# A change to a kernel

A Trainium2 kernel in raw Bass. Each change is traced through the code before it is run; then its result is given, and at the end why.

## The inputs

From the reference program:

~~~python
kernel_name = 'mk_gnn_ffn_d1_gnn_r8_351ed9'
~~~

The reference program's inputs, by name, type and shape:

~~~text
x: float32 [6250, 256]
src: int32 [206250]
dst: int32 [206250]
L0_gnn_W: float32 [4, 256, 64]
L0_gnn_a_src: float32 [4, 64]
L0_gnn_a_dst: float32 [4, 64]
L0_ffn_gate_w: float32 [256, 16]
L0_ffn_gate_b: float32 [16]
L0_ffn_w1: float32 [16, 256, 512]
L0_ffn_b1: float32 [16, 512]
L0_ffn_w2: float32 [16, 512, 256]
L0_ffn_b2: float32 [16, 256]
L0_ffn_gamma: float32 [256]
L0_ffn_beta: float32 [256]
~~~

## The kernel

This version passes the check below. Parts that the changes do not touch are left out, as marked.

~~~python
import math
from contextlib import ExitStack
import concourse.bass as bass
from concourse import mybir
F32 = mybir.dt.float32
I32 = mybir.dt.int32
BF16 = mybir.dt.bfloat16
ALU = mybir.AluOpType
ACT = mybir.ActivationFunctionType
AX = mybir.AxisListType
P = 128
G = 4
# ... lines 13 to 24 left out
RMAX = bass.bass_isa.ReduceOp.max
# ... lines 26 to 29 left out
SOON = AHEAD + 1
SLACK = 4
HAND_ROWS = (4, 3)
# ... lines 33 to 38 stand in the diff
    counted = rounds is None
    if counted:
        rounds = (count - head - tail) // unroll
    def peeled(i):
        for stage, lag in stages:
            if 0 <= i - lag and (not counted or i - lag < count):
                stage(i - lag, (i - lag) % unroll, (i - lag) // unroll)
    for i in range(head):
        peeled(i)
    if callable(rounds):
        rounds = rounds()
    with eng.Fori(0, rounds) as r:
        for u in range(unroll):
            for stage, lag in stages:
                at = head + u - lag
                stage(r * unroll + at, at % unroll, r + at // unroll)
    if counted:
        for i in range(head + rounds * unroll, count + last):
            peeled(i)
        return
    for i in range(last):
        for stage, lag in stages:
            if i < lag:
                at = head + i - lag
                stage(rounds * unroll + at, at % unroll, rounds + at // unroll)
# ... lines 64 to 72 left out
def early(item, depth):
    return isinstance(item, int) and item < depth
def gnn_moe_kernel(nc, E, x, x_turned, src_cols, dst_cols, dst_flat, dst_last, W, a_src, a_dst, gate_w, gate_b, w1, b1, w2, b2, gamma, beta, out):
    N, D = out.shape
    HEADS, DH = a_src.shape
    EXPERTS, _, F = w1.shape
    TOP = 2
    NT = -(-N // P)
    REST = N - (NT - 1) * P
    KD = D // P
    FC = F // P
    ROW = D + HEADS
# ... lines 85 to 89 left out
    FULL = E // (G * P)
    VISITS = FULL + NT
# ... lines 92 to 95 left out
    DR, NA = 4, AHEAD_TILES
    HEAD = (NA * P * TOP - EXPERTS * (P - 1)) // P // DR * DR
    MOST = (N * TOP + EXPERTS * (P - 1)) // P
    TILES = HEAD + -(-(MOST - HEAD) // DR) * DR
# ... lines 100 to 106 left out
    norm_rows = nc.dram_tensor("norm_rows", [NT * P, D], F32).ap()
    pair_rows = nc.dram_tensor("pair_rows", [(TOP * NT + TILES) * P, D], F32).ap()
    whole = ExitStack()
    def sem(name):
        return nc.alloc_semaphore(name=name)
    def sb(ctx, name, shape, dt=F32):
        return ctx.enter_context(nc.sbuf_tensor(name, shape, dt))
    def ps(ctx, name, shape=(P, 512)):
        return ctx.enter_context(nc.psum_tensor(name, list(shape), F32))
    def over(ap, shape):
        return ap.to_broadcast(shape)
    with whole:
# ... lines 119 to 123 left out
        slot_ends = sb(whole, "slot_ends", [P, TILES, 2], I32)
        tile_word = sb(whole, "tile_word", [1, TILES], I32)
        run_table = sb(whole, "run_table", [1, 2, 2 * EXPERTS], I32)
# ... lines 127 to 164 left out
        def bulk_rstd(step, stats, at, ready, kept=None):
# ... lines 166 to 173 left out
        def stepper(eng, semaphore, base=0):
            count = [0]
            def step(instruction):
                count[0] += 1
                instruction.then_inc(semaphore, 1)
                eng.wait_ge(semaphore, base + count[0])
            return step
        apart = sem("apart")
# ... lines 182 to 201 left out
        with ExitStack() as ctx:
# ... lines 203 to 230 left out
            block = ctx.enter_context(nc.Block())
# ... lines 232 to 234 left out
            def _(sp):
                sp.dma_start(wcat[:, :, 0:D], W).then_inc(a_w, 16)
                def load_rows(part):
# ... lines 238 to 240 left out
                    else:
                        for i, landed in enumerate(a_piece):
                            piece = slice(i * PIECE, (i + 1) * PIECE)
                            sp.dma_start(xs[:, piece, :], x[:, piece, :]).then_inc(landed, 16)
# ... lines 245 to 258 left out
                for t in range(NT):
                    sp.wait_ge(a_z, t + 1)
                    sp.dma_start(z_table[t * P:(t + 1) * P, :], z_out[:, t % ZR, 0:ROW]).then_inc(a_store[t % ZR], 16)
# ... lines 262 to 280 left out
            def _(act):
# ... lines 282 to 297 left out
                def copy_z(t, s, r):
# ... lines 299 to 305 left out
                    nc.scalar.activation(z_out[:, s % ZR, :], psZ[s % 4][:, 0:D + 2 * HEADS], ACT.Copy,
                                         scale=rstd[:, bass.ds(t, 1)]).then_inc(a_z, 1)
                pipeline(act, NT, PART, PART, [(next_root, 0), (copy_z, 0), (zero_sums, 0)], tail=PART + 1)
            @block.gpsimd
            def _(pool):
# ... lines 311 to 328 left out
                def arrive(part):
                    pool.wait_ge(a_x[part], 16)
                    pool.sem_inc(a_arrived, 1)
                def arrive_turned(pieces):
                    for i in pieces:
                        pool.wait_ge(a_xT[i], 16)
                        pool.sem_inc(a_turned, 1)
                for landed in a_piece[1:]:
                    pool.wait_ge(landed, 16)
# ... lines 338 to 353 left out
            def _(dve):
# ... lines 355 to 372 left out
                def tile_stats(t, s, r):
                    nc.vector.bn_stats(stats[:, bass.ds(t, 1), :].rearrange("p o s -> p (o s)"),
                                       xs[:, bass.ds(t, 1), :].rearrange("p o c -> p (o c)")).then_inc(a_stats, 1)
# ... lines 376 to 417 left out
                def aside(t, s, r):
# ... lines 419 to 427 left out
                    if t == TABLES + 3:
# ... lines 429 to 434 left out
                        nc.vector.tensor_scalar(below[:, 0, 0:VISITS], iota_w[:, 0:VISITS], thr[:, 2:3], None, ALU.is_ge).then_inc(a_ge, 1)
# ... lines 436 to 480 left out
            def _(pe):
# ... lines 482 to 486 left out
                def aside(t, s, r):
                    if not isinstance(t, int):
                        return
                    if t == TABLES + 2:
                        pe.wait_ge(a_b1, 16)
                        nc.tensor.transpose(psW[:, 0:EXPERTS * FC], b1_sb[:, :], ident[0:EXPERTS * FC, 0:EXPERTS * FC]).then_inc(a_b1_ps, 1)
# ... lines 493 to 495 left out
                    if t == TABLES + 4:
                        pe.wait_ge(a_ge, 2)
                        nc.tensor.matmul(psA[1][:, 0:VISITS], ones[0:NT, :], below[0:NT, 0, 0:VISITS], start=True, stop=True).then_inc(a_cnt, 1)
                        nc.tensor.matmul(psA[2][:, 0:GROUPS], ones[0:NT, :], below[0:NT, 1, 0:GROUPS], start=True, stop=True).then_inc(a_cnt, 1)
                        nc.tensor.matmul(psA[0][:, 0:1], ones[0:NT, :], thr[0:NT, 4:5], start=True, stop=True).then_inc(a_cnt, 1)
                def project(t, s, r):
                    if early(t, 1):
                        pe.wait_ge(a_centred, KD)
# ... lines 504 to 518 left out
        b_over = sem("b_over"); b_go = sem("b_go")
# ... lines 520 to 526 left out
        b_astep = sem("b_astep"); b_asquare = sem("b_asquare"); b_ahot = sem("b_ahot")
        b_msg = sem("b_msg"); b_sum = sem("b_sum"); b_acc = sem("b_acc"); b_es = sem("b_es")
        b_fstep = sem("b_fstep"); b_reset = sem("b_reset"); b_rden = sem("b_rden"); b_scaled = sem("b_scaled"); b_added = sem("b_added")
        b_stats = sem("b_stats"); b_var = sem("b_var")
        b_root = sem("b_root"); b_ready = sem("b_ready"); b_xn = sem("b_xn"); b_xT_ps = sem("b_xT_ps"); b_xT = sem("b_xT")
        b_log_ps = sem("b_log_ps"); b_log = sem("b_log"); b_saved = [sem(f"b_saved{i}") for i in range(2)]
# ... lines 533 to 547 left out
        XN = 2
# ... lines 549 to 555 left out
        assert sorted(one.num for one in PER_PASS) == list(range(b_pstep.num, b_saved[-1].num + 1))
# ... lines 557 to 574 left out
        assert NA in [tiles.stop for tiles in CHOSEN]
# ... lines 576 to 581 left out
        A_LIST = A_PAST + 8 * PIECES + 7
        A_STEPS = A_LIST + TOP * NA + 2
# ... lines 584 to 591 left out
        with ExitStack() as ctx:
# ... lines 593 to 619 left out
            xn = sb(ctx, "xnb", [P, XN, D])
            xnT = sb(ctx, "xnTb", [P, XN, D])
            taken_a = sb(ctx, "taken_a", [P, EXPERTS, NA], BF16)
            cum_a = sb(ctx, "cum_a", [P, 1 + EXPERTS * NA], BF16)
            upto = sb(ctx, "upto", [P, 1 + EXPERTS])
            before_a, through_a = (cum_a[:, lo:lo + EXPERTS * NA].rearrange("p (e t) -> p e t", e=EXPERTS) for lo in range(2))
            small_i = sb(ctx, "small_i", [P, 2, EXPERTS], I32)
            own_a = sb(ctx, "own_a", [P, 2, EXPERTS, PIECE_TILES])
            slot_ai = sb(ctx, "slot_ai", [P, 2, TOP, NA], I32)
            low_a = sb(ctx, "low_a", [P, 3, P])
            high_a = sb(ctx, "high_a", [P, 3, CA + EXPERTS])
            parts_a = sb(ctx, "parts_a", [P, 2, TOP, NA])
            slot_a = parts_a[:, 0, :, :]
            HI, LO = range(2)
            def aside_of(s):
                return psM[s % 2][:, ROW:2 * D]
            END, HAS, TURN, COUNT, FIRST, LIMIT, LEFT, BASE, BEYOND, NTH = range(10)
# ... lines 637 to 645 stand in the diff
                        return sum(G - (h in BY_HAND) for h in range(s, upto, RING))
                    def relay(g, s, r):
                        sp.wait_ge(b_landed[s], 16 * (k * gathered(s, GROUPS) + gathered(s, g + 1)))
# ... lines 649 to 651 left out
                    def load_pair(g, at):
                        sp.dma_start(dst_bc[:, 2 * at:2 * at + 2, :].rearrange("p o f -> p (o f)"),
                                     over(dst_rows[bass.ds(g * (G * P), 2 * G * P)].unsqueeze(0), [P, 2 * G * P])).then_inc(b_dst[at], 16)
                    def replace_pair(g, at):
                        done = sp.value_load(group_free[:, g + 1 - ROWS + RING:g + 2 - ROWS + RING], min_val=1, max_val=VISITS)
# ... lines 657 to 661 left out
                    def fetch_row(m, p):
                        chunk = HAND_GROUPS[m] * G + G - 1
                        row = sp.value_load(src_idx[p:p + 1, chunk:chunk + 1]).with_bounds(min_val=0, max_val=NT * P - 1)
                        sp.dma_start(side[p:p + 1, m % 2, :], z_table[bass.ds(row, 1), :]).then_inc(b_side[m % 2], 16)
# ... lines 666 to 691 left out
                    for done, total in ((b_group, GROUPS), (b_rows, PAIRS), (b_S, VISITS), (b_ST, VISITS), (b_dest, VISITS), (b_estep, 4 * VISITS),
                                        (b_arg, VISITS), (b_p, VISITS), (b_msg, VISITS + 1), (b_sum, VISITS), (b_acc, VISITS), (b_es, VISITS),
                                        (b_astep, A_STEPS), (b_asquare, TOP * NA), (b_ahot, TOP * NA), (b_fstep, FIN_STEPS), (b_reset, NT), (b_rden, NB), (b_scaled, NT), (b_added, NT), (b_stats, NT), (b_var, len(SPANS)),
                                        (b_root, len(SPANS)), (b_ready, len(SPANS)), (b_xn, NT), (b_xT_ps, NT), (b_xT, NT), (b_log_ps, NT), (b_log, NT),
                                        *((b_saved[i], 16 * len(range(i, NT, XN))) for i in range(XN)), (b_pstep, PASS_STEPS), (b_nodes, 1)):
                        sp.wait_ge(done, total)
                    sp.wait_ge(b_over, 4 * k + 4)
                    sp.sem_inc(apart, 1)
                    sp.sem_clear(range(b_pstep.num, b_saved[-1].num + 1))
                    sp.sem_inc(b_go, 1)
            @block.gpsimd
# ... lines 703 to 708 stand in the diff
                        pool.sem_inc(apart, 1)
                        for c in range(G - 1 if g in BY_HAND else G):
                            at = src_idx[:, g * G + c:g * G + c + 1]
                            nc.gpsimd.indirect_dma_start(ring[:, s, c, :], None, z_table,
                                                         bass.IndirectOffsetOnAxis(ap=at, axis=0)).then_inc(b_landed[s], 16)
# ... lines 714 to 721 stand in the diff
                step(nc.vector.tensor_copy(nodes[:, :, 0:HEADS], esed[:, :, HEADS:SH]))
                step(nc.vector.tensor_copy(passes_left[:, 0:1], npass_i[:, :]))
# ... lines 724 to 729 stand in the diff
                        made[0] += 1
                        instruction.then_inc(b_pstep, 1)
                        dve.wait_ge(b_pstep, made[0])
                    den = acc[:, :, D:ROW]
# ... lines 734 to 750 left out
                    dve.sem_inc(apart, 1)
                    def make_ST(v, s, r):
# ... lines 753 to 760 left out
                        nc.vector.tensor_scalar(ST[:, s % MR, :], dst_bc[:, bass.ds(slot, 1), :].rearrange("p o f -> p (o f)"), iota_p[:, 0:1], None, ALU.is_equal).then_inc(b_ST, 1)
# ... lines 762 to 767 left out
                    def e_sum(v, s, r):
                        dve.wait_ge(b_dest, min(v + BANKED - s % BANKED, VISITS))
# ... lines 770 to 807 left out
                    def finish(i):
                        for n, tiles in enumerate(BATCHES):
                            at = slice(tiles.start, tiles.stop)
                            if i == CLOSES[n]:
                                dve.wait_ge(b_acc, DUE[tiles.stop - 1])
# ... lines 813 to 815 left out
                        if i + 1 in WEIGHED:
                            t, _ = WEIGHED[i + 1]
                            dve.wait_ge(b_scaled, t + 1)
# ... lines 819 to 821 left out
                        for p, batches in enumerate(SPANS):
# ... lines 823 to 827 left out
                            if i == ADDED[batches[-1]] + 2:
# ... lines 829 to 832 left out
                                dve.sem_inc(b_ready, 1)
                        if i - 2 in NORMED:
                            t, _ = NORMED[i - 2]
                            dve.wait_ge(b_log_ps, t + 1)
                            nc.vector.tensor_tensor(logits[:, t - CHOSEN_OF[t].start, :], psL, gate_row[:, :], ALU.add).then_inc(b_log, 1)
                        for lot in range(LOTS):
                            if i - 2 - lot in NORMED:
                                t, _ = NORMED[i - 2 - lot]
                                if t == CHOSEN_OF[t][-1]:
                                    dve.wait_ge(b_log, t + 1)
# ... lines 843 to 848 left out
                    def ahead(i):
# ... lines 850 to 852 left out
                        if i == AT:
# ... lines 854 to 858 left out
                            nc.vector.tensor_tensor(taken_a[:, :, :], *(hot[:, k, 0:NA, :].rearrange("p t e -> p e t") for k in range(TOP)), ALU.add).then_inc(b_astep, 1)
# ... lines 860 to 950 left out
                        if i == ON_TABLE:
                            in_turn()
                            nc.vector.tensor_scalar(slot_ends[:, 0:HEAD, 1], listed[:, 0:HEAD], -1.0, None, ALU.add).then_inc(b_astep, 1)
                            in_turn()
                            nc.vector.tensor_scalar(slot_ends[:, 0:HEAD, 0], slot_ends[:, 0:HEAD, 1], TOP.bit_length() - 1, None, ALU.arith_shift_right).then_inc(b_astep, 1)
                            assert early_steps[0] == A_STEPS
                    def take_aside(i, beside):
# ... lines 958 to 968 left out
                        if i == ON_RUN:
# ... lines 970 to 977 left out
                            nc.vector.tensor_copy(run_table[:, :, 0:EXPERTS],
                                                  beside[0:1, 2 * HEAD:2 * HEAD + 2 * EXPERTS].rearrange("p (a n) -> p a n", a=2)).then_inc(b_astep, 1)
# ... lines 980 to 995 left out
                    def accumulate(v, s, r):
                        if isinstance(v, int) and v + MSG_TO_ACC >= VISITS:
                            tile = dve.value_load(visit_tile[0:1, v:v + 1], min_val=0, max_val=NT - 1)
                        else:
                            tile = ((word[0] >> (RING.bit_length() - 1)) & (TILE_SPAN - 1)).with_bounds(min_val=0, max_val=NT - 1)
                        dve.wait_ge(b_sum, v + 1)
                        if not early(v, 1):
                            dve.wait_ge(b_acc, v)
                        dve.wait_ge(b_reset, min(v, NT - 1) + 1)
                        if v + SUMMED in WEIGHED:
                            dve.wait_ge(b_scaled, WEIGHED[v + SUMMED][0] + 1)
                        take_aside(v + SUMMED - 1, aside_of(s))
                        at = acc[:, bass.ds(tile, 1), :].rearrange("p o c -> p (o c)")
                        nc.vector.tensor_tensor(at, at, psM[s % 2][:, 0:ROW], ALU.add).then_inc(b_acc, 1)
                    written_out(VISITS, SR, [(e_sum, AHEAD), (look_up, AHEAD + 1), (e_add, AHEAD), (make_ST, 0), (e_lrelu, AHEAD),
                                                       (accumulate, AHEAD + 1 + MSG_TO_ACC), (e_shift, AHEAD), (one_hot, AHEAD + 1),
                                                       (e_clamp, AHEAD), (message, AHEAD + 1), (finish, None), (ahead, None)], steps=FINISH)
# ... lines 1013 to 1023 stand in the diff
                        if not early(v, 2):
                            act.wait_ge(b_msg, v)
                        nc.scalar.activation(psP[s % 2][:, G * HEADS:G * HEADS + G], dst_col[:, bass.ds(group * G, G)], ACT.Identity,
                                             bias=visit_base[:, v:v + 1])
                    def open_group(v, s, r):
                        group = act.value_load(visit_group[:, v:v + 1], min_val=0, max_val=GROUPS - 1)
# ... lines 1030 to 1032 left out
                        if not early(v, 4):
                            act.wait_ge(b_arg, v - 3)
                        nc.scalar.copy(es_edge[:, s % 4, :, :],
                                       ring[:, bass.ds(slot, 1), :, D:ROW].rearrange("p o g h -> p (o g) h")).then_inc(b_es, 1)
                    def exponent(v, s, r):
                        act.wait_ge(b_arg, v + 1)
                        if not early(v, MR):
                            act.wait_ge(b_sum, v - MR + 1)
                        nc.scalar.activation(msg[:, s % MR, :, D:ROW], earg[:, s % 4, 0, :].rearrange("p (g h) -> p g h", g=G),
                                             ACT.Exp)
                        nc.scalar.activation(psP[s % 2][:, 0:G * HEADS], earg[:, s % 4, 0, :], ACT.Exp).then_inc(b_p, 1)
                    def finish(i):
# ... lines 1045 to 1050 left out
                        if i in WEIGHED:
                            t, n = WEIGHED[i]
                            act.wait_ge(b_rden, n + 1)
                            act.wait_ge(b_acc, min(i - SUMMED, VISITS))
# ... lines 1055 to 1059 left out
                            last.then_inc(b_scaled, 1)
# ... lines 1061 to 1065 left out
                        if i in NORMED:
                            t, p = NORMED[i]
                            act.wait_ge(b_ready, p + 1)
                            if t >= XN:
                                act.wait_ge(b_xT_ps, t - XN + 1)
                                act.wait_ge(b_saved[t % XN], 16 * (t // XN))
                            nc.scalar.activation(xn[:, t % XN, :], xs[:, t, :], ACT.Identity, bias=shift[:, t:t + 1], scale=rstd[:, t:t + 1]).then_inc(b_xn, 1)
                        if i - 1 in NORMED:
                            t, _ = NORMED[i - 1]
                            act.wait_ge(b_xn, t + 1)
                            act.dma_start(norm_rows[t * P:(t + 1) * P, :], xn[:, t % XN, :]).then_inc(b_saved[t % XN], 16)
                        if i - 3 in NORMED:
                            t, _ = NORMED[i - 3]
                            act.wait_ge(b_xT_ps, t + 1)
                            if t >= XN:
                                act.wait_ge(b_log_ps, t - XN + 1)
                            nc.scalar.copy(xnT[:, t % XN, :], psT[:, 0:D]).then_inc(b_xT, 1)
                    def ahead(i):
                        u = i - 3 - ON_LISTS
                        if not 0 <= u < TOP * NA:
# ... lines 1086 to 1092 left out
                        nc.scalar.activation(low, iota_f[:, :], ACT.Square, bias=parts_a[:, LO, k, t:t + 1])
                        nc.scalar.activation(high, iota_f[:, 0:CA + EXPERTS], ACT.Square, bias=parts_a[:, HI, k, t:t + 1]).then_inc(b_asquare, 1)
                        act.wait_ge(b_asquare, u + 1)
# ... lines 1096 to 1107 stand in the diff
                        tile = pe.value_load(visit_tile[0:1, v:v + 1], min_val=0, max_val=NT - 1)
                        pe.wait_ge(b_ST, v + 1)
                        if s % BANKED == 0 and not early(v, SR):
                            pe.wait_ge(b_arg, v - SR + BANKED)
                        for c in range(G):
                            last = nc.tensor.matmul(dest_of(s)[:, c * THIRDS * SH:(c + 1) * THIRDS * SH], ST[:, s % MR, c * P:(c + 1) * P],
                                                    node_thirds[:, bass.ds(tile, 1), :, :].rearrange("p o k c -> p (o k c)"),
                                                    start=True, stop=True)
                        last.then_inc(b_dest, 1)
                    def aside(i, beside):
                        if i == ON_SMALL:
                            pe.wait_ge(b_astep, A_CUM)
                            nc.tensor.matmul(beside[:, 0:EXPERTS], ones_h[:, :], through_a[:, :, NA - 1], start=True, stop=True)
# ... lines 1121 to 1136 left out
                    def weigh(v, s, r):
                        pe.wait_ge(b_msg, v + 2)
                        pe.wait_ge(b_S, v + 1)
                        if not early(v, 2):
                            pe.wait_ge(b_acc, v - 1)
                        aside(v + SUMMED - 1, aside_of(s))
                        for c in range(G):
                            last = nc.tensor.matmul(psM[s % 2][:, 0:ROW], S[:, s % MR, c, :], msg[:, s % MR, c, :],
                                                    start=c == 0, stop=c == G - 1)
                        last.then_inc(b_sum, 1)
                    def finish(i):
                        if i in NORMED:
                            t, _ = NORMED[i]
                            pe.wait_ge(b_xT, t + 1)
                            for c in range(KD):
                                last = nc.tensor.matmul(psL, xnT[:, t % XN, c * P:(c + 1) * P], gate[:, c, :],
                                                        start=c == 0, stop=c == KD - 1)
                            last.then_inc(b_log_ps, 1)
                        if i + 1 in NORMED:
                            t, _ = NORMED[i + 1]
                            pe.wait_ge(b_xn, t + 1)
                            if t:
                                pe.wait_ge(b_log, t)
                            for c in range(KD):
# ... lines 1161 to 1183 stand in the diff
        R_SHARE = R_CUM + 3
        R_SMALL = R_SHARE + 18
        R_OWN = R_SMALL + 2 + 3
        R_TURN = R_OWN + 1
        AT_RANK, AT_RUNS, AT_MERGE, AT_LISTS = 7, 14, 18, 21
        assert AT_LISTS + NR + 2 <= HEAD - 2
        d_w1 = sem("d_w1"); d_b2 = [sem(f"d_b2{i}") for i in range(DR)]
        d_rows = [sem(f"d_rows{i}") for i in range(DR)]
# ... lines 1192 to 1202 stand in the diff
            hid = sb(ctx, "hid", [P, 2, FC, P])
            y_sb = sb(ctx, "y_sb", [P, DR, D])
            taken_r = sb(ctx, "taken_r", [P, NR, EXPERTS], BF16)
# ... lines 1206 to 1219 left out
            slot_ri = sb(ctx, "slot_ri", [P, 3, TOP, NR], I32)
            parts_r = sb(ctx, "parts_r", [P, 2, TOP, NR])
            low_r = sb(ctx, "low_r", [P, 2, TOP, P], BF16)
# ... lines 1223 to 1229 stand in the diff
            run_ps, sum_ps, table_ps = (psR[0:1, RUNS + lo:RUNS + hi] for lo, hi in ((0, LATE), (LATE, 2 * LATE), (2 * LATE, 2 * LATE + 2 * EXPERTS)))
            list_ps, merge_ps, turn_ps = psB[:, 0:2 * LATE], psB[:, 2 * LATE:3 * LATE], psB[0:EXPERTS, 3 * LATE:3 * LATE + P]
            assert RUNS + 2 * LATE + 2 * EXPERTS <= 2 * D and 3 * LATE + P <= 2 * D
            ALL, HAS, TURN, FIRST, COUNT, END, OFFSET, NTH = range(8)
            A_END, A_HAS, A_LEFT, A_NTH = 0, 1, 6, 9
            psX = [ps(ctx, f"psXd{i}") for i in range(2)]
            psH = [ps(ctx, f"psHd{i}") for i in range(2)]
# ... lines 1237 to 1248 stand in the diff
                    load_run(sp, e, n % WIN)
# ... lines 1250 to 1276 stand in the diff
                def transpose(j, s, r):
                    pe.wait_ge(d_rows[s], 16 * (r + 1))
                    if not early(j, 2):
                        pe.wait_ge(d_xT, j - 1)
                    for c in range(KD):
                        last = nc.tensor.transpose(psX[s % 2][:, c * P:(c + 1) * P], rows_sb[:, s, c * P:(c + 1) * P], ident[:, :])
                    last.then_inc(d_xT_ps, 1)
                def up(j, s, r):
                    pe.wait_ge(d_w1, j + 1)
                    pe.wait_ge(d_xT, j + 1)
                    if not early(j, 2):
                        pe.wait_ge(d_hid, j - 1)
                    for f in range(FC):
                        for c in range(KD):
                            last = nc.tensor.matmul(psH[s % 2][:, f * P:(f + 1) * P], w1_sb[:, s % 2, c, f * P:(f + 1) * P],
                                                    xT[:, s % 2, c, :], start=c == 0, stop=c == KD - 1)
# ... lines 1293 to 1303 left out
                def route(j, s, r):
                    if not isinstance(j, int) or j >= HEAD:
                        return
                    if j == AT_RANK:
                        pe.wait_ge(c_vstep, R_CUM)
                        nc.tensor.matmul(count_ps, ones_h[:, :], cum_r[:, NR, :], start=True, stop=True)
                        nc.tensor.matmul(rank_ps, strict_h[:, :], taken_r[:, :, :].rearrange("p t e -> p (t e)"), start=True, stop=False)
                        nc.tensor.matmul(rank_ps, ones_h[:, :], cum_r[:, 0:NR, :].rearrange("p t e -> p (t e)"), start=False, stop=True).then_inc(c_ps, 1)
                    if j == AT_RUNS:
                        pe.wait_ge(c_vstep, R_SMALL)
# ... lines 1314 to 1319 left out
                        nc.tensor.transpose(turn_ps, listed[:, CA:CA + EXPERTS], ident[:, :]).then_inc(c_ps, 1)
                    if j == AT_MERGE:
                        pe.wait_ge(c_vstep, R_TURN)
                        nc.tensor.matmul(merge_ps, left_r[:, :], first_r[:, :], start=True, stop=True).then_inc(c_ps, 1)
                    if 0 <= j + 1 - AT_LISTS < NR:
                        u = j + 1 - AT_LISTS
                        pe.wait_ge(c_hot, u + 1)
# ... lines 1327 to 1329 left out
                        last.then_inc(c_put, 1)
                pipeline(pe, None, DR, HEAD, [(transpose, 0), (up, 1), (down, 2), (route, 0)], rounds=lambda: load_rounds(pe))
            @block.scalar
            def _(act):
                def copy_w1(j, s, r):
# ... lines 1335 to 1337 left out
                    act.wait_ge(d_w, run * 32 + 32)
                    if not early(j, 2):
                        act.wait_ge(d_up, j - 1)
                    nc.scalar.copy(w1_sb[:, s % 2, :, :].rearrange("p c f -> p (c f)"),
                                   w_all[:, bass.ds(slot, 1), 0:KD * F].rearrange("p o f -> p (o f)")).then_inc(d_w1, 1)
                    if not early(j, DR):
                        act.wait_ge(d_y, j - DR + 2)
                    act.dma_start(b2_sb[:, s, :], over(b2[bass.ds(e, 1), :], [P, D])).then_inc(d_b2[s], 16)
                def relu(j, s, r):
                    e = act.value_load(tile_word[0:1, bass.ds(j, 1)], min_val=0, max_val=2 * EXPERTS * EXPERTS - 1) & (EXPERTS - 1)
                    act.wait_ge(d_up, j + 1)
                    if not early(j, 2):
                        act.wait_ge(d_down, j - 1)
                    for f in range(FC):
                        last = nc.scalar.activation(hid[:, s % 2, f, :], psH[s % 2][:, f * P:(f + 1) * P], ACT.Relu,
                                                    bias=b1T[:, bass.ds(e, 1), f:f + 1].rearrange("p o f -> p (o f)"))
                    last.then_inc(d_hid, 1)
                def gaps(j, s, r):
                    if isinstance(j, int) and j == 2:
                        act.wait_ge(c_vstep, R_GAP)
                        nc.scalar.activation(gap[:, 1, :], gap[:, 0, :], ACT.Exp).then_inc(c_exp, 1)
# ... lines 1359 to 1369 stand in the diff
                def copy_xT(j, s, r):
                    dve.wait_ge(d_xT_ps, j + 1)
                    if not early(j, 2):
                        dve.wait_ge(d_up, j - 1)
                    nc.vector.tensor_copy(xT[:, s % 2, :, :].rearrange("p c t -> p (c t)"), psX[s % 2][:, 0:D]).then_inc(d_xT, 1)
                def add_row(j, s, r):
                    dve.wait_ge(d_b2[s], 16 * (r + 1))
                    dve.wait_ge(d_xT_ps, j + 1)
                    nc.vector.tensor_tensor(b2_sb[:, s, :], b2_sb[:, s, :], rows_sb[:, s, :], ALU.add).then_inc(d_base, 1)
                def add_b2(j, s, r):
# ... lines 1380 to 1382 left out
                def add_beta(j, s, r):
                    if isinstance(j, int) and j < HEAD:
                        lo, hi = (NT * at // HEAD for at in (j, j + 1))
# ... lines 1386 to 1388 left out
                def step(instruction):
                    steps[0] += 1
                    instruction.then_inc(c_vstep, 1)
                    dve.wait_ge(c_vstep, steps[0])
                def route(j, s, r):
# ... lines 1394 to 1405 left out
                    if j == 9:
                        dve.wait_ge(c_exp, 1)
# ... lines 1408 to 1411 left out
                    if j == 11:
                        dve.wait_ge(c_ps, 1)
# ... lines 1414 to 1443 left out
                    if j == 17:
                        dve.wait_ge(c_ps, 2)
# ... lines 1446 to 1450 left out
                    if j == 18:
# ... lines 1452 to 1459 left out
                        ends, experts = run_table[:, 0, EXPERTS:2 * EXPERTS], run_table[:, 1, EXPERTS:2 * EXPERTS]
# ... lines 1461 to 1463 left out
                        dve.sem_inc(c_table, 1)
# ... lines 1465 to 1474 left out
                    if 0 <= j - AT_LISTS < NR:
                        u = j - AT_LISTS
                        if u >= 2:
                            dve.wait_ge(c_put, u - 1)
                        for k in range(TOP):
                            lo, hi = (parts_r[:, a, k, u:u + 1] for a in range(2))
                            nc.vector.tensor_scalar(low_r[:, u % 2, k, :], iota_h[:, :], lo, None, ALU.is_equal)
                            nc.vector.tensor_scalar(high_r[:, u % 2, k, 0, :], iota_h[:, HEAD:TILES], hi, val[:, k, 0:1], ALU.is_equal, ALU.mult)
                            last = nc.vector.tensor_scalar(high_r[:, u % 2, k, 1, :], iota_h[:, HEAD:TILES], hi, float(NA + u), ALU.is_equal, ALU.mult)
                        last.then_inc(c_hot, 1)
                    value, spare = found[:, 0, :], found[:, 1, :]
                    if j == HEAD - 2:
                        dve.wait_ge(c_put, NR)
                        dve.wait_ge(c_ps, 3)
# ... lines 1489 to 1492 left out
                        step(nc.vector.tensor_tensor(value[:, 0:CA - HEAD], value[:, 0:CA - HEAD], listed[:, HEAD:CA], ALU.add))
                    if j == HEAD - 1:
                        step(nc.vector.tensor_scalar(spare, value, 0.0, None, ALU.is_equal))
                        step(nc.vector.tensor_tensor(spare, spare, found[:, 2, :], ALU.mult))
                        step(nc.vector.scalar_tensor_tensor(out=slot_ends[:, HEAD:TILES, 1], in0=value, scalar=-1.0, in1=spare, op0=ALU.add, op1=ALU.add))
                        step(nc.vector.tensor_scalar(found_i[:, :], value, -1.0, 0.0, ALU.add, ALU.max))
# ... lines 1499 to 1505 stand in the diff
        e_got = [sem(f"e_got{i}") for i in range(ER)]
        e_diag = sem("e_diag"); e_diag2 = sem("e_diag2"); e_unit = sem("e_unit"); e_ps = sem("e_ps"); e_sum = sem("e_sum"); e_fin = sem("e_fin"); e_var = sem("e_var"); e_root = sem("e_root")
        e_y = sem("e_y"); e_out = [sem(f"e_out{i}") for i in range(ER)]
        with ExitStack() as ctx:
# ... lines 1510 to 1514 left out
            @block.scalar
            def _(act):
# ... lines 1517 to 1519 left out
                def spread_shares(t, s, r):
                    if not early(t, DG):
                        act.wait_ge(e_ps, t - DG + 1)
                    nc.scalar.activation(diag[:, s % DG, 0, :], ident[:, :], ACT.Copy, scale=share[:, 0, bass.ds(t, 1)]).then_inc(e_diag, 1)
# ... lines 1524 to 1543 left out
            def _(dve):
# ... lines 1545 to 1547 left out
                def variance(t, s, r):
                    dve.wait_ge(e_sum, t + 1)
                    dve.sem_inc(apart, 1)
# ... lines 1551 to 1562 left out
            def _(pool):
                def spread_second(t, s, r):
                    if not early(t, DG):
                        pool.wait_ge(e_ps, t - DG + 1)
                    nc.gpsimd.tensor_tensor(diag[:, s % DG, 1, :], ident[:, :], over(share[:, 1, bass.ds(t, 1)], [P, P]), ALU.mult).then_inc(e_diag2, 1)
                def finish(t, s, r):
                    pool.wait_ge(e_unit, t + 1)
                    nc.gpsimd.tensor_tensor(y[:, s, :], y[:, s, :], xs[:, bass.ds(t, 1), :].rearrange("p o c -> p (o c)"), ALU.add).then_inc(e_y, 1)
# ... lines 1571 to 1573 left out
            def _(sp):
                def load(t, s, r):
# ... lines 1576 to 1580 left out
                    else:
                        sp.dma_start(got[:, s, 0:TOP, :], pairs[bass.ds(t * P, P), :, :]).then_inc(e_got[s], 16)
                def store(t, s, r):
# ... lines 1584 to 1587 left out
                    else:
                        sp.dma_start(out[bass.ds(t * P, P), :], y[:, s, :]).then_inc(e_out[s], 16)
# ... lines 1590 to 1596 left out
def kernel(**inputs):
# ... lines 1598 to 1604 left out
    rows = _np.zeros((tiles * P, d), _np.float32)
    rows[:n] = inputs["x"]
    rows = rows.reshape(tiles, P, d)
# ... lines 1608 to 1632 left out
~~~

## The check

Each version is built for the chip and then run in the instruction-level simulator with its race detector on. The run must end, and the outputs must be finite and agree with the reference within bounds. A version can fail by a data race, a semaphore race, a deadlock, NaN or inf, wrong values, a read of memory that it has not written, or a refusal by the build. The simulator fills memory that was never written with NaN and refuses most reads of bytes that still belong to an earlier tile.

## Change 1, to the kernel above

~~~diff
--- before.py
+++ after.py
@@ -33,6 +33,7 @@
 LADDER = 4
 AHEAD_TILES = 30
 WIN = 8
+FIRST_RUNS = 2
 def pipeline(eng, count, unroll, head, stages, tail=0, rounds=None):
     last = max(lag for _, lag in stages)
     head = -(-head // unroll) * unroll
@@ -637,9 +638,10 @@
             turns_a = sb(ctx, "turns_a", [EXPERTS, EXPERTS])
             def dest_of(s):
                 return psE[s // BANKED][:, (s % BANKED) * G * THIRDS * SH:(s % BANKED + 1) * G * THIRDS * SH]
-            block = ctx.enter_context(nc.Block())
+            block = whole.enter_context(nc.Block())
             @block.sync
             def _(sp):
+                sp.sem_inc(b_go, 1)
                 npass = sp.value_load(npass_i[0:1, 0:1], min_val=1, max_val=PASSES_MAX)
                 with sp.Fori(0, npass) as k:
                     def gathered(s, upto):
@@ -703,6 +705,8 @@
             def _(pool):
                 npass = pool.value_load(npass_i[0:1, 0:1], min_val=1, max_val=PASSES_MAX)
                 with pool.Fori(0, npass) as k:
+                    pool.wait_ge(b_go, k + 1)
+                    pool.sem_inc(apart, 1)
                     def gather(g, s, r):
                         done = pool.value_load(group_free[:, bass.ds(g, 1)], min_val=0, max_val=VISITS)
                         pool.wait_ge(b_msg, done + 1)
@@ -714,8 +718,11 @@
                     for g in range(GROUPS):
                         gather(g, g % RING, g // RING)
                     pool.drain()
+                    pool.wait_ge(b_astep, A_STEPS)
+                    pool.wait_ge(b_scaled, NA)
+                    for i in range(XN):
+                        pool.wait_ge(b_saved[i], 16 * len(range(i, NA, XN)))
                     pool.sem_inc(b_over, 1)
-                    pool.wait_ge(b_go, k + 1)
             @block.vector
             def _(dve):
                 step = stepper(dve, b_vstep)
@@ -724,6 +731,8 @@
                 step(nc.vector.tensor_copy(reverse[:, :], reverse_i[:, :]))
                 npass = dve.value_load(npass_i[0:1, 0:1], min_val=1, max_val=PASSES_MAX)
                 with dve.Fori(0, npass) as k:
+                    dve.wait_ge(b_go, k + 1)
+                    dve.sem_inc(apart, 1)
                     dve.sem_inc(b_msg, 1)
                     made = [0]
                     def pass_step(instruction):
@@ -1013,11 +1022,12 @@
                     dve.wait_ge(b_acc, VISITS)
                     dve.wait_ge(b_fstep, FIN_STEPS)
                     dve.sem_inc(b_over, 1)
-                    dve.wait_ge(b_go, k + 1)
             @block.scalar
             def _(act):
                 npass = act.value_load(npass_i[0:1, 0:1], min_val=1, max_val=PASSES_MAX)
                 with act.Fori(0, npass) as k:
+                    act.wait_ge(b_go, k + 1)
+                    act.sem_inc(apart, 1)
                     held = []
                     def locate(v, s, r):
                         group = held.pop(0)
@@ -1096,12 +1106,14 @@
                         nc.scalar.activation(low, low, ACT.Relu, bias=ones[:, 0:1], scale=-1.0)
                         nc.scalar.activation(high, high, ACT.Relu, bias=val[:, k, t:t + 1], scale=val_neg[:, k, t:t + 1]).then_inc(b_ahot, 1)
                     written_out(VISITS, SR, [(open_group, AHEAD + 2), (locate, AHEAD + 3), (exponent, AHEAD + 3), (finish, None), (ahead, None)], steps=FINISH)
+                    act.wait_ge(b_acc, VISITS)
                     act.sem_inc(b_over, 1)
-                    act.wait_ge(b_go, k + 1)
             @block.tensor
             def _(pe):
                 npass = pe.value_load(npass_i[0:1, 0:1], min_val=1, max_val=PASSES_MAX)
                 with pe.Fori(0, npass) as k:
+                    pe.wait_ge(b_go, k + 1)
+                    pe.sem_inc(apart, 1)
                     pe.wait_ge(b_nodes, 1)
                     pe.sem_inc(apart, 1)
                     def destination(v, s, r):
@@ -1161,23 +1173,27 @@
                                 last = nc.tensor.transpose(psT[:, c * P:(c + 1) * P], xn[:, t % XN, c * P:(c + 1) * P], ident[:, :])
                             last.then_inc(b_xT_ps, 1)
                     written_out(VISITS, SR, [(destination, 0), (weigh, AHEAD + 1), (finish, None)], steps=FINISH)
+                    pe.wait_ge(b_log, NT)
                     pe.sem_inc(b_over, 1)
-                    pe.wait_ge(b_go, k + 1)
         graph.close()
         sums.close()
         EXPERT_BYTES = 4 * (KD * F + FC * D)
-        w_all = nc.alloc_sbuf_tensor_at("w_all", [P, WIN, KD * F + FC * D], F32,
-                                        offset=(nc.sbuf_usable_end - WIN * EXPERT_BYTES) // 32 * 32)
+        assert 4 * (DR * D + 2 * KD * F) + FIRST_RUNS * EXPERT_BYTES <= 4 * NA * ROW
+        experts = whole.enter_context(ExitStack())
+        rows_sb = sb(experts, "rows_sb", [P, DR, D])
+        w1_sb = sb(experts, "w1_sb", [P, 2, KD, F])
+        d_early = sem("d_early")
+        w_all = sb(experts, "w_all", [P, WIN, KD * F + FC * D])
         d_w = sem("d_w")
-        def load_run(eng, e, s):
+        def load_run(eng, e, s, landed=d_w):
             eng.dma_start(w_all[:, s, 0:KD * F].rearrange("p (c f) -> p c f", f=F),
-                          w1[bass.ds(e, 1)].rearrange("o (c p) f -> p (o c) f", p=P)).then_inc(d_w, 16)
+                          w1[bass.ds(e, 1)].rearrange("o (c p) f -> p (o c) f", p=P)).then_inc(landed, 16)
             eng.dma_start(w_all[:, s, KD * F:].rearrange("p (c f) -> p c f", f=D),
-                          w2[bass.ds(e, 1)].rearrange("o (c p) f -> p (o c) f", p=P)).then_inc(d_w, 16)
+                          w2[bass.ds(e, 1)].rearrange("o (c p) f -> p (o c) f", p=P)).then_inc(landed, 16)
         def load_rounds(eng):
             eng.wait_ge(c_routed, 1)
             return eng.value_load(tile_rounds[0:1, 0:1], min_val=1, max_val=(TILES - HEAD) // DR)
-        c_vstep = sem("c_vstep"); c_exp = sem("c_exp"); c_ps = sem("c_ps"); c_hot = sem("c_hot"); c_put = sem("c_put"); c_table = sem("c_table"); c_routed = sem("c_routed")
+        c_vstep = sem("c_vstep"); c_exp = sem("c_exp"); c_ps = sem("c_ps"); c_hot = sem("c_hot"); c_put = sem("c_put"); d_edges = sem("d_edges"); c_table = sem("c_table"); c_routed = sem("c_routed")
         NR = NT - NA
         R_GAP = 1
         R_CUM = R_GAP + 3 + NR
@@ -1192,11 +1208,8 @@
         d_stored = [sem(f"d_stored{i}") for i in range(DR)]; d_src = sem("d_src"); d_dst = sem("d_dst")
         d_xT_ps = sem("d_xT_ps"); d_xT = sem("d_xT"); d_up = sem("d_up"); d_hid = sem("d_hid")
         d_down = sem("d_down"); d_y = sem("d_y"); d_done = sem("d_done"); d_base = sem("d_base");
-        block = whole.enter_context(nc.Block())
         with ExitStack() as ctx:
-            w1_sb = sb(ctx, "w1_sb", [P, 2, KD, F])
             b2_sb = sb(ctx, "b2_sb", [P, DR, D])
-            rows_sb = sb(ctx, "rows_sb", [P, DR, D])
             src_sb = sb(ctx, "src_sb", [P, DR, 1], I32)
             dst_sb = sb(ctx, "dst_sb", [P, DR, 1], I32)
             xT = sb(ctx, "xT", [P, 2, KD, P])
@@ -1223,7 +1236,6 @@
             high_r = sb(ctx, "high_r", [P, 2, TOP, 2, LATE], BF16)
             found = sb(ctx, "found", [P, 3, LATE])
             found_i = sb(ctx, "found_i", [P, LATE], I32)
-            assert nc.sbuf_bytes_remaining >= WIN * EXPERT_BYTES + 32
             psR = ps(ctx, "psRd"); psB = ps(ctx, "psBd")
             RUNS = (NR + 1) * EXPERTS
             rank_ps, count_ps = psR[:, 0:NR * EXPERTS], psR[:, NR * EXPERTS:RUNS]
@@ -1237,12 +1249,12 @@
             psY = [ps(ctx, f"psYd{i}") for i in range(2)]
             @block.sync
             def _(sp):
-                for n in range(2 * EXPERTS):
+                sp.sem_inc(d_edges, 1)
+                for n in range(FIRST_RUNS, 2 * EXPERTS):
                     if n == EXPERTS:
                         sp.wait_ge(c_table, 1)
                     e = sp.value_load(run_table[0:1, 1, n:n + 1], min_val=0, max_val=EXPERTS - 1)
-                    if n:
-                        sp.wait_ge(d_w, 32 * n)
+                    sp.wait_ge(d_w, 32 * n)
                     if n >= WIN:
                         done = sp.value_load(run_table[0:1, 0, n - WIN:n - WIN + 1], min_val=0, max_val=TILES)
                         sp.wait_ge(d_y, done + 1)
@@ -1250,27 +1262,45 @@
                 sp.wait_ge(d_w, 32 * 2 * EXPERTS)
             @block.gpsimd
             def _(pool):
+                PUT = DR + 2
+                def load_early(n):
+                    load_run(pool, pool.value_load(run_table[0:1, 1, n:n + 1], min_val=0, max_val=EXPERTS - 1), n, d_early)
+                def pass_on(n):
+                    pool.wait_ge(d_early, 32 * (n + 1))
+                    pool.sem_inc(d_w, 32)
                 def fetch(j, s, r):
+                    if early(j, DR + FIRST_RUNS) and j >= DR:
+                        pass_on(j - DR)
+                        if j - DR + 1 < FIRST_RUNS:
+                            load_early(j - DR + 1)
                     if not early(j, DR):
                         pool.wait_ge(d_base, j - DR + 1)
-                    pool.wait_ge(d_src, j + 1)
+                    at = slot_ends[:, j, 0:1] if early(j, HEAD) else src_sb[:, s, :]
+                    if not early(j, HEAD):
+                        pool.wait_ge(d_src, j - HEAD + 1)
                     pool.sem_inc(apart, 1)
-                    nc.gpsimd.indirect_dma_start(rows_sb[:, s, :], None, norm_rows,
-                                                 bass.IndirectOffsetOnAxis(ap=src_sb[:, s, :], axis=0)).then_inc(d_rows[s], 16)
+                    rows = norm_rows[0:NA * P, :] if early(j, HEAD) else norm_rows
+                    nc.gpsimd.indirect_dma_start(rows_sb[:, s, :], None, rows,
+                                                 bass.IndirectOffsetOnAxis(ap=at, axis=0)).then_inc(d_rows[s], 16)
                 def put(j, s, r):
                     pool.wait_ge(d_y, j + 2)
-                    pool.wait_ge(d_dst, j + 1)
+                    at = slot_ends[:, j, 1:2] if early(j, HEAD - PUT) else dst_sb[:, s, :]
+                    if not early(j, HEAD - PUT):
+                        pool.wait_ge(d_dst, j - (HEAD - PUT) + 1)
                     pool.sem_inc(apart, 1)
-                    nc.gpsimd.indirect_dma_start(pair_rows, bass.IndirectOffsetOnAxis(ap=dst_sb[:, s, :], axis=0),
+                    nc.gpsimd.indirect_dma_start(pair_rows, bass.IndirectOffsetOnAxis(ap=at, axis=0),
                                                  y_sb[:, s, :], None).then_inc(d_stored[s], 16)
                 held = []
                 def pool_rounds():
+                    pool.wait_ge(d_edges, 1)
                     held.append(load_rounds(pool))
                     return held[0]
-                pipeline(pool, None, DR, HEAD, [(fetch, 0), (put, DR + 2)], rounds=pool_rounds)
+                load_early(0)
+                pipeline(pool, None, DR, HEAD, [(fetch, 0), (put, PUT)], rounds=pool_rounds)
                 rounds = held[0]
                 for s in range(DR):
                     pool.wait_ge(d_stored[s], rounds * 16 + 16 * (HEAD // DR))
+                pool.wait_ge(d_w, 32 * 2 * EXPERTS)
                 pool.sem_inc(d_done, 1)
             @block.tensor
             def _(pe):
@@ -1359,11 +1389,16 @@
                 pipeline(act, None, DR, HEAD, [(copy_w1, 0), (relu, 2), (gaps, 0)], rounds=lambda: load_rounds(act))
             @block.vector
             def _(dve):
+                PUT = DR + 2
                 def copy_src(j, s, r):
+                    if early(j, HEAD):
+                        return
                     if not early(j, DR):
                         dve.wait_ge(d_rows[s], 16 * r)
                     nc.vector.tensor_copy(src_sb[:, s, :], slot_ends[:, bass.ds(j, 1), 0]).then_inc(d_src, 1)
                 def copy_dst(j, s, r):
+                    if early(j, HEAD - PUT):
+                        return
                     if not early(j, DR):
                         dve.wait_ge(d_stored[s], 16 * r)
                     nc.vector.tensor_copy(dst_sb[:, s, :], slot_ends[:, bass.ds(j, 1), 1]).then_inc(d_dst, 1)
@@ -1499,7 +1534,7 @@
                         step(nc.vector.tensor_scalar(slot_ends[:, HEAD:TILES, 0], found_i[:, :], TOP.bit_length() - 1, None, ALU.arith_shift_right))
                         dve.sem_inc(c_routed, 1)
                 dve.sem_inc(d_y, 1)
-                pipeline(dve, None, DR, HEAD, [(copy_src, 0), (copy_xT, 3), (add_row, 4), (copy_dst, 6), (add_b2, 6), (add_beta, 0), (route, 0)],
+                pipeline(dve, None, DR, HEAD, [(copy_src, 0), (copy_xT, 3), (add_row, 4), (copy_dst, PUT), (add_b2, 6), (add_beta, 0), (route, 0)],
                          rounds=lambda: load_rounds(dve))
         ER, DG = 16, 8
         EVEN = REST // 16 * 16
~~~

### Trace

1. The hunks, in order.
   - `FIRST_RUNS = 2` is new.
   - The message phase's `nc.Block()` moves from `ctx` to `whole`, and the later `block = whole.enter_context(...)` goes. The message and expert phases now share one block, so no block end separates them.
   - SP increments `b_go` once before its loop. The other four engines wait `b_go >= k + 1` at the top of a pass instead of the bottom.
   - Pool waits before its `b_over`: `b_astep`, `b_scaled`, `b_saved`. Act waits `b_acc`; PE waits `b_log`.
   - `rows_sb`, `w1_sb` and `w_all` are stacked in `experts`. `d_early` and `d_edges` are new.
   - SP loads runs 2 and up; Pool loads runs 0 and 1.
   - `fetch` and `put` index `slot_ends` directly for early tiles. `copy_src` and `copy_dst` skip those tiles.

2. Pass handshake. SP sets `b_go` to 1, so pass k=0 waits 1. After the clear SP makes it 2, and k=1 waits 2. `b_go` is allocated outside the cleared range (`b_pstep` to `b_saved1`), since the `PER_PASS` assert starts that range at `b_pstep`. Can an engine of pass 1 increment `b_msg` before the clear? `dve.sem_inc(b_msg, 1)` stands behind its new wait, which needs the increment that follows the clear.

3. Clear after the last pass. Pool, DVE, Act and PE run on into the expert phase while SP still waits. They touch only `d_`/`c_` semaphores there. SP clears after `b_over >= 4k+4`, and each engine's last `b_` wait precedes its own `b_over`. SP's list waits for the totals of `b_saved`, `b_astep` and `b_log`, so no late increment can cross the clear.

4. Pool's intermediate waits. For `b_saved[i]`, NA=30 and XN=2 give 16*15=240. Could a later save's parts fill that count while an earlier one is in flight? Act waits `b_saved[t % XN] >= 16 * (t // XN)` before it rewrites the slot and issues the next save. Save t=30 on slot 0 therefore waits for 240 first, and the number is unambiguous. `b_scaled` is single steps from Act.

5. Pool's first expert write, `load_early(0)`, goes to `w_all` slot 0, and the fetches go to `rows_sb`. The assert bounds rows, `w1_sb` and two runs by `4 * NA * ROW`, the size of the first NA tiles of `acc`. Are those tiles dead? Act has scaled them. DVE may still read tile 29 to add it, but scaled, from `psW`, not from `acc`. The saves of tiles 0..29 need `b_xn`, which needs `b_ready`, hence DVE's statistics after the add. The `b_saved` waits close that reader as well. That `acc` starts where `experts` starts is in left-out lines; the assert shows it is intended, but the address is not printed.

6. Data read by early fetches. `slot_ends[:, 0:HEAD, :]` and `run_table[..., 0:EXPERTS]` come from DVE steps counted by `b_astep`, and Pool waits `A_STEPS`. Later DVE writes go to `HEAD:TILES` and `EXPERTS:2 * EXPERTS`, which are disjoint. `norm_rows[0:NA * P]` is complete after `b_saved`. Stores of later tiles may still be in flight, but the narrowed source excludes them. HEAD counts only tiles that NA tiles fill for certain: NA*P*TOP minus the worst padding.

7. Later fetches read all of `norm_rows`. `pool.wait_ge(d_edges, 1)` in `pool_rounds` stands before the loop, and SP increments it after its totals on `b_saved`. Every j >= HEAD is in or after that loop.

8. Index counts. In the loop the first `put` has j=HEAD-6. `copy_dst` returns for plain j below HEAD-6, so its first increment is for HEAD-6, and the wait `j - (HEAD - PUT) + 1` is 1. The first `fetch` there has j=HEAD and waits `d_src >= 1`. Slot reuse is guarded: `copy_src` waits `d_rows[s] >= 16 * r`, and `copy_dst` waits `d_stored[s] >= 16 * r`. Loop and tail indices are register expressions, so `early` is false for them on both sides.

9. `d_w`. Pool waits `d_early >= 32`, then adds 32. At j=5 it waits 64 and adds 32 more. SP's first load, n=2, waits `32 * 2 = 64`, so SP's DMA increments cannot mix with Pool's. For run 0, Act's wait for 32 can only be met after both weight DMAs have landed. The final Pool wait is 32*2*EXPERTS, which SP reaches.

10. Deadlock around the handover. At j=4 Pool passes on run 0, loads run 1, then waits `d_base >= 1`. `add_row(0)` needs `d_b2[0]` (Act, after run 0) and `d_xT_ps >= 1`; before it, DVE's `copy_xT(1)` needs transpose 1, which PE issues before `up(0)`. If Act stands at tile 1 wanting run 1, `d_base` 1 is still reachable, then j=5 gives `d_w` 64. If tile 1 wants run 2, SP loads it without Pool's tiles. No cycle with tile 0 in run 0.

11. PSUM handover. PE enters after `b_log >= NT`, so DVE has read the last `psL` and Act the last `psT`. `b_acc` for all visits precedes the late norm work, so `psM` is read out. Expert banks are written first by PE; other engines only read them.

12. SBUF handover for Act and DVE. Act writes `w1_sb` after `d_w >= 32`, so the chain of step 5 covers it. It then issues the `b2_sb` DMA, possibly while PE still reads `xnT`. DVE's small expert buffers are written once `b_log_ps` NT was seen, so PE and Act compute has ended, but Act's last `xn` saves may be in flight. Do these land on `xn` or `xnT`? They follow `w_all`, which has eight runs, while `xn` stands late in the message phase behind `ring`, `S` and `msg`. Those earlier buffers are finished once `b_acc` is VISITS. The deciding sizes and lines are left out, so no overlap is shown.

13. Space. `w_all` used to be fixed at the end with an assert on the remaining bytes; now the same bytes sit in the stack, so the expert phase needs no more. `experts` stays open in the final phase, whose `got`, `y` and `diag` come on top. The total cannot be formed from printed lines. This is a remaining risk of refusal.

14. SP against later slots. Slots 2 and up are written by SP after all its totals, so `acc` tiles past NA are finished.

15. Weighing. No printed line yields a certain fault. The handshake, counts and handover chains close. The riskiest new access is Pool's early write of `rows_sb` and `w_all` over `acc`, closed by the `b_saved` waits and the size assert. Left open are addresses of the small expert buffers against `xn`, a possible race, and final-phase space. The forecast is a pass.

Verdict before the run: it passes the check (chance of passing: 66 in 100).

### Result

The version passed the check.

## Why change 1 passed

A near version failed with a semaphore race:

~~~text
SemaphoreRace: Activation (I-90397) waits for semaphore $148 d_w >= 32, which can be met by Pool (I-86782) (incremented it to 16), Pool (I-86783) (incremented it to 32) and also by Pool (I-86797) (incremented it to 48), Pool (I-86798) (incremented it to 64): on hardware the wait may pass after either.
~~~

From that version to this one:

~~~diff
--- before.py
+++ after.py
@@ -1183,11 +1183,12 @@
         rows_sb = sb(experts, "rows_sb", [P, DR, D])
         w1_sb = sb(experts, "w1_sb", [P, 2, KD, F])
+        d_early = sem("d_early")
         w_all = sb(experts, "w_all", [P, WIN, KD * F + FC * D])
         d_w = sem("d_w")
-        def load_run(eng, e, s):
+        def load_run(eng, e, s, landed=d_w):
             eng.dma_start(w_all[:, s, 0:KD * F].rearrange("p (c f) -> p c f", f=F),
-                          w1[bass.ds(e, 1)].rearrange("o (c p) f -> p (o c) f", p=P)).then_inc(d_w, 16)
+                          w1[bass.ds(e, 1)].rearrange("o (c p) f -> p (o c) f", p=P)).then_inc(landed, 16)
             eng.dma_start(w_all[:, s, KD * F:].rearrange("p (c f) -> p c f", f=D),
-                          w2[bass.ds(e, 1)].rearrange("o (c p) f -> p (o c) f", p=P)).then_inc(d_w, 16)
+                          w2[bass.ds(e, 1)].rearrange("o (c p) f -> p (o c) f", p=P)).then_inc(landed, 16)
         def load_rounds(eng):
             eng.wait_ge(c_routed, 1)
@@ -1263,5 +1264,14 @@
             def _(pool):
                 PUT = DR + 2
+                def load_early(n):
+                    load_run(pool, pool.value_load(run_table[0:1, 1, n:n + 1], min_val=0, max_val=EXPERTS - 1), n, d_early)
+                def pass_on(n):
+                    pool.wait_ge(d_early, 32 * (n + 1))
+                    pool.sem_inc(d_w, 32)
                 def fetch(j, s, r):
+                    if early(j, DR + FIRST_RUNS) and j >= DR:
+                        pass_on(j - DR)
+                        if j - DR + 1 < FIRST_RUNS:
+                            load_early(j - DR + 1)
                     if not early(j, DR):
                         pool.wait_ge(d_base, j - DR + 1)
@@ -1286,6 +1296,5 @@
                     held.append(load_rounds(pool))
                     return held[0]
-                for n in range(FIRST_RUNS):
-                    load_run(pool, pool.value_load(run_table[0:1, 1, n:n + 1], min_val=0, max_val=EXPERTS - 1), n)
+                load_early(0)
                 pipeline(pool, None, DR, HEAD, [(fetch, 0), (put, PUT)], rounds=pool_rounds)
                 rounds = held[0]
~~~

The easiest place to break is the handover of weight runs 0 and 1 to Act. Both are now loaded from Pool's queue, and Act's copy for run 0 waits for `run * 32 + 32`, which is 32.

In the near version Pool issued both runs at once, four DMAs of 16 each, all on `d_w`. The message says that `d_w >= 32` can be met by I-86782 and I-86783, and also by I-86797 and I-86798. The four increments are the w1 and w2 loads of runs 0 and 1, since the near version's Pool code has no other increment of `d_w`. Increments from run 1 could fill the count while run 0 was still landing. The Trainium skill's DMA page gives the same rule: two DMAs in flight on one semaphore make an intermediate value say nothing about which has landed.

The passing version lands both runs on `d_early`. `load_early(0)` is issued alone. `pool.wait_ge(d_early, 32 * (n + 1))` waits for all 32 before `pool.sem_inc(d_w, 32)`, and only then is `load_early(1)` issued. So `d_early` 32 means run 0 and 64 means both. `d_w` goes to 32 and 64 by Pool's own ordered steps. SP's first load, n=2, waits `32 * n` = 64, so its DMA increments cannot mix in either.

On a chip. No chip run of this version is shown, and a pass in the simulator leaves that open.

The trace in hindsight. The forecast was right. Step 9 decided it: it traced `d_early` 32 and 64 and `d_w` 32 and 64 correctly, though step 15 ranked the write over `acc` as riskier.

Step 3 is false in "They touch only `d_`/`c_` semaphores there": Pool's `fetch` and `put` also run `pool.sem_inc(apart, 1)`. `apart` lies outside the cleared range, so the finding stands.

Step 10 is false in "SP loads it without Pool's tiles": SP waits `d_w` 64, which Pool gives at j=5, after its j=4 wait `d_base >= 1`. With tile 0 in run 0 there is still no cycle.

Steps 5, 12 and 13 rested on unprinted addresses and sizes. The result settles for the simulator that no race was reported there and that space sufficed.

To carry over. When DMA loads move to another queue and several are issued together, check that each wait on their shared semaphore is at a value only the intended loads can produce; here run 1 is not issued until run 0's full 32 has been waited for.
